# Ordering the two readers of the mixer's PSUM tile `ps_r` in the software-pipelined first layer (LayerNorm 2 on ScalarE, residual sum on VectorE)

A Trainium2 kernel in raw Bass, reviewed for correctness before it was run.

## The reference

~~~python
import numpy as np
import jax
import jax.numpy as jnp
def _softmax(x, axis=-1):
    return jax.nn.softmax(x, axis=axis)
def _gelu(x):
    return jax.nn.gelu(x, approximate=True)
def _silu(x):
    return jax.nn.silu(x)
def _sigmoid(x):
    return jax.nn.sigmoid(x)
def _layernorm(x, axis=-1, eps=1e-05):
    m = jnp.mean(x, axis=axis, keepdims=True)
    v = jnp.var(x, axis=axis, keepdims=True)
    return (x - m) / jnp.sqrt(v + eps)
def _scatter_add(tgt, idx, src, axis=0):
    return tgt.at[idx].add(src)
def _segment_sum(src, seg, n):
    return jax.ops.segment_sum(src, seg, n)
kernel_name = 'mk_conv_preact_d2_conv_nhwc384_r2_5b3025'
def setup_inputs(seed: int=0):
    np.random.seed(seed)
    _w = jnp.asarray
    def _rec_inputs():
        import jax
        import jax.numpy as jnp
        _gk = jax.random.key(seed)
        x = -0.000357 + 1 * jax.random.normal(jax.random.fold_in(_gk, 1), (16, 56, 56, 192), jnp.float32)
        return x
    x = _rec_inputs()
    def _L0_conv_setup():
        import jax, jax.numpy as jnp
        import numpy as np
        WS = 7
        EPS = 1e-05
        def _ln(x, w, b):
            mu = jnp.mean(x, axis=-1, keepdims=True)
            var = jnp.mean((x - mu) ** 2, axis=-1, keepdims=True)
            return (x - mu) / jnp.sqrt(var + EPS) * w + b
        def _mamba(xw, A, Bm, Cm):
            xB = xw @ Bm
            xs = jnp.swapaxes(xB, 0, 1)
            def step(h, xb):
                h = xb + h @ A
                return (h, h)
            h0 = jnp.zeros_like(xs[0])
            _, hs = jax.lax.scan(step, h0, xs)
            h = jnp.swapaxes(hs, 0, 1)
            return h @ Cm
        key = jax.random.key(seed)
        ks = jax.random.split(key, 12)
        dim = 192
        hid = 4 * dim
        s = 1.0 / np.sqrt(dim)
        d = {}
        d['x'] = jax.random.normal(ks[0], (16, 56, 56, dim), jnp.float32)
        d['A'] = jax.random.normal(ks[1], (dim, dim), jnp.float32) * (1.0 / dim)
        d['Bm'] = jax.random.normal(ks[2], (dim, dim), jnp.float32) * s
        d['Cm'] = jax.random.normal(ks[3], (dim, dim), jnp.float32) * s
        d['ln1_w'] = jnp.ones((dim,), jnp.float32)
        d['ln1_b'] = jnp.zeros((dim,), jnp.float32)
        d['ln2_w'] = jnp.ones((dim,), jnp.float32)
        d['ln2_b'] = jnp.zeros((dim,), jnp.float32)
        d['W1'] = jax.random.normal(ks[4], (dim, hid), jnp.float32) * s
        d['b1'] = jnp.zeros((hid,), jnp.float32)
        d['W2'] = jax.random.normal(ks[5], (hid, dim), jnp.float32) * (1.0 / np.sqrt(hid))
        d['b2'] = jnp.zeros((dim,), jnp.float32)
        return d
    _L0_conv_all = _L0_conv_setup()
    _L0_conv_in = {k: v for k, v in _L0_conv_all.items() if k in ('A', 'Bm', 'Cm', 'ln1_w', 'ln1_b', 'ln2_w', 'ln2_b', 'W1', 'b1', 'W2', 'b2')}
    del _L0_conv_all
    def _L1_conv_setup():
        import jax, jax.numpy as jnp
        import numpy as np
        WH, WW = (7, 7)
        S0, S1 = (3, 3)
        NH = 12
        C = 192
        def _rel_pos_index(wh, ww):
            coords = np.stack(np.meshgrid(np.arange(wh), np.arange(ww), indexing='ij')).reshape(2, -1)
            rel = coords[:, :, None] - coords[:, None, :]
            rel = rel.transpose(1, 2, 0).astype(np.int64)
            rel[..., 0] += wh - 1
            rel[..., 1] += ww - 1
            rel[..., 0] *= 2 * ww - 1
            return rel.sum(-1)
        def _shift_mask(ph, pw, wh, ww, s0, s1):
            img = np.zeros((ph, pw), dtype=np.float32)
            cnt = 0
            for hs in ((0, ph - wh), (ph - wh, ph - s0), (ph - s0, ph)):
                for ws in ((0, pw - ww), (pw - ww, pw - s1), (pw - s1, pw)):
                    img[hs[0]:hs[1], ws[0]:ws[1]] = cnt
                    cnt += 1
            win = img.reshape(ph // wh, wh, pw // ww, ww).transpose(0, 2, 1, 3).reshape(-1, wh * ww)
            diff = win[:, None, :] - win[:, :, None]
            return np.where(diff != 0, -100.0, 0.0).astype(np.float32)
        key = jax.random.key(seed)
        ks = jax.random.split(key, 6)
        return {'x': jax.random.normal(ks[0], (32, 56, 56, C), jnp.float32), 'qkv_w': jax.random.normal(ks[1], (3 * C, C), jnp.float32) * 0.02, 'qkv_b': jax.random.normal(ks[2], (3 * C,), jnp.float32) * 0.02, 'proj_w': jax.random.normal(ks[3], (C, C), jnp.float32) * 0.02, 'proj_b': jax.random.normal(ks[4], (C,), jnp.float32) * 0.02, 'rpb_table': jax.random.normal(ks[5], ((2 * WH - 1) * (2 * WW - 1), NH), jnp.float32) * 0.02}
    _L1_conv_all = _L1_conv_setup()
    _L1_conv_in = {k: v for k, v in _L1_conv_all.items() if k in ('qkv_w', 'qkv_b', 'proj_w', 'proj_b', 'rpb_table')}
    del _L1_conv_all
    return {'x': x, 'L0_conv_A': _L0_conv_in['A'], 'L0_conv_Bm': _L0_conv_in['Bm'], 'L0_conv_Cm': _L0_conv_in['Cm'], 'L0_conv_ln1_w': _L0_conv_in['ln1_w'], 'L0_conv_ln1_b': _L0_conv_in['ln1_b'], 'L0_conv_ln2_w': _L0_conv_in['ln2_w'], 'L0_conv_ln2_b': _L0_conv_in['ln2_b'], 'L0_conv_W1': _L0_conv_in['W1'], 'L0_conv_b1': _L0_conv_in['b1'], 'L0_conv_W2': _L0_conv_in['W2'], 'L0_conv_b2': _L0_conv_in['b2'], 'L1_conv_qkv_w': _L1_conv_in['qkv_w'], 'L1_conv_qkv_b': _L1_conv_in['qkv_b'], 'L1_conv_proj_w': _L1_conv_in['proj_w'], 'L1_conv_proj_b': _L1_conv_in['proj_b'], 'L1_conv_rpb_table': _L1_conv_in['rpb_table']}
def reference(x, L0_conv_A, L0_conv_Bm, L0_conv_Cm, L0_conv_ln1_w, L0_conv_ln1_b, L0_conv_ln2_w, L0_conv_ln2_b, L0_conv_W1, L0_conv_b1, L0_conv_W2, L0_conv_b2, L1_conv_qkv_w, L1_conv_qkv_b, L1_conv_proj_w, L1_conv_proj_b, L1_conv_rpb_table):
    import jax
    import jax.numpy as jnp
    def _L0_conv_ref(x, A, Bm, Cm, ln1_w, ln1_b, ln2_w, ln2_b, W1, b1, W2, b2):
        import jax, jax.numpy as jnp
        import numpy as np
        WS = 7
        EPS = 1e-05
        def _ln(x, w, b):
            mu = jnp.mean(x, axis=-1, keepdims=True)
            var = jnp.mean((x - mu) ** 2, axis=-1, keepdims=True)
            return (x - mu) / jnp.sqrt(var + EPS) * w + b
        def _mamba(xw, A, Bm, Cm):
            xB = xw @ Bm
            xs = jnp.swapaxes(xB, 0, 1)
            def step(h, xb):
                h = xb + h @ A
                return (h, h)
            h0 = jnp.zeros_like(xs[0])
            _, hs = jax.lax.scan(step, h0, xs)
            h = jnp.swapaxes(hs, 0, 1)
            return h @ Cm
        Bn, H, W, C = x.shape
        ws = WS
        w = x.reshape(Bn, H // ws, ws, W // ws, ws, C)
        w = w.transpose(0, 1, 3, 2, 4, 5).reshape(-1, ws * ws, C)
        w = _ln(w, ln1_w, ln1_b)
        w = _mamba(w, A, Bm, Cm)
        xr = w.reshape(Bn, H // ws, W // ws, ws, ws, C)
        xr = xr.transpose(0, 1, 3, 2, 4, 5).reshape(Bn, H, W, C)
        y = _ln(xr, ln2_w, ln2_b)
        y = jax.nn.gelu(y @ W1 + b1, approximate=False) @ W2 + b2
        return xr + y
    def _L1_conv_ref(x, qkv_w, qkv_b, proj_w, proj_b, rpb_table):
        import jax, jax.numpy as jnp
        import numpy as np
        WH, WW = (7, 7)
        S0, S1 = (3, 3)
        NH = 12
        C = 192
        def _rel_pos_index(wh, ww):
            coords = np.stack(np.meshgrid(np.arange(wh), np.arange(ww), indexing='ij')).reshape(2, -1)
            rel = coords[:, :, None] - coords[:, None, :]
            rel = rel.transpose(1, 2, 0).astype(np.int64)
            rel[..., 0] += wh - 1
            rel[..., 1] += ww - 1
            rel[..., 0] *= 2 * ww - 1
            return rel.sum(-1)
        def _shift_mask(ph, pw, wh, ww, s0, s1):
            img = np.zeros((ph, pw), dtype=np.float32)
            cnt = 0
            for hs in ((0, ph - wh), (ph - wh, ph - s0), (ph - s0, ph)):
                for ws in ((0, pw - ww), (pw - ww, pw - s1), (pw - s1, pw)):
                    img[hs[0]:hs[1], ws[0]:ws[1]] = cnt
                    cnt += 1
            win = img.reshape(ph // wh, wh, pw // ww, ww).transpose(0, 2, 1, 3).reshape(-1, wh * ww)
            diff = win[:, None, :] - win[:, :, None]
            return np.where(diff != 0, -100.0, 0.0).astype(np.float32)
        b, h, w, c = x.shape
        pad_b, pad_r = (-h % WH, -w % WW)
        x = jnp.pad(x, ((0, 0), (0, pad_b), (0, pad_r), (0, 0)))
        ph, pw = (h + pad_b, w + pad_r)
        s0 = 0 if WH >= ph else S0
        s1 = 0 if WW >= pw else S1
        if s0 + s1 > 0:
            x = jnp.roll(x, (-s0, -s1), axis=(1, 2))
        nwh, nww = (ph // WH, pw // WW)
        nw = nwh * nww
        N = WH * WW
        hd = c // NH
        xw = x.reshape(b, nwh, WH, nww, WW, c).transpose(0, 1, 3, 2, 4, 5).reshape(b * nw, N, c)
        qkv = xw @ qkv_w.T + qkv_b
        qkv = qkv.reshape(b * nw, N, 3, NH, hd).transpose(2, 0, 3, 1, 4)
        q, k, v = (qkv[0] * hd ** (-0.5), qkv[1], qkv[2])
        attn = jnp.einsum('bhnd,bhmd->bhnm', q, k)
        rel_idx = _rel_pos_index(WH, WW)
        bias = rpb_table[rel_idx.reshape(-1)].reshape(N, N, NH).transpose(2, 0, 1)
        attn = attn + bias[None]
        if s0 + s1 > 0:
            mask = jnp.asarray(_shift_mask(ph, pw, WH, WW, s0, s1))
            attn = attn.reshape(b, nw, NH, N, N) + mask[None, :, None]
            attn = attn.reshape(b * nw, NH, N, N)
        attn = jax.nn.softmax(attn, axis=-1)
        out = jnp.einsum('bhnm,bhmd->bhnd', attn, v).transpose(0, 2, 1, 3).reshape(b * nw, N, c)
        out = out @ proj_w.T + proj_b
        out = out.reshape(b, nwh, nww, WH, WW, c).transpose(0, 1, 3, 2, 4, 5).reshape(b, ph, pw, c)
        if s0 + s1 > 0:
            out = jnp.roll(out, (s0, s1), axis=(1, 2))
        return out[:, :h, :w, :]
    def _gn(v, G=32, eps=1e-05):
        B_, H_, W_, C_ = v.shape
        g = v.reshape(B_, H_, W_, G, C_ // G)
        m = jnp.mean(g, axis=(1, 2, 4), keepdims=True)
        s = jnp.var(g, axis=(1, 2, 4), keepdims=True)
        return ((g - m) / jnp.sqrt(s + eps)).reshape(v.shape)
    def _ln_c(v, eps=1e-06):
        m = jnp.mean(v, axis=-1, keepdims=True)
        s = jnp.var(v, axis=-1, keepdims=True)
        return (v - m) / jnp.sqrt(s + eps)
    def _ln_t(v, eps=1e-05):
        m = jnp.mean(v, axis=-1, keepdims=True)
        s = jnp.var(v, axis=-1, keepdims=True)
        return (v - m) / jnp.sqrt(s + eps)
    def _to_tokens(v):
        B_, H_, W_, C_ = v.shape
        return v.reshape(B_, H_ * W_, C_)
    def _from_tokens(t, like):
        return t.reshape(like.shape)
    x = x + _L0_conv_ref(_gn(x), L0_conv_A, L0_conv_Bm, L0_conv_Cm, L0_conv_ln1_w, L0_conv_ln1_b, L0_conv_ln2_w, L0_conv_ln2_b, L0_conv_W1, L0_conv_b1, L0_conv_W2, L0_conv_b2)
    x = x + _L1_conv_ref(_gn(x), L1_conv_qkv_w, L1_conv_qkv_b, L1_conv_proj_w, L1_conv_proj_b, L1_conv_rpb_table)
    return x
_drawn_inputs = setup_inputs
def setup_inputs(seed=0):
    import zlib
    import numpy as np
    out = dict(_drawn_inputs(seed))
    spreads = {'L0_conv_ln1_w': (1.0, 0.2),
     'L0_conv_ln1_b': (0.0, 0.1),
     'L0_conv_ln2_w': (1.0, 0.2),
     'L0_conv_ln2_b': (0.0, 0.1),
     'L0_conv_b1': (0.0, 0.1),
     'L0_conv_b2': (0.0, 0.1)}
    factors = {'L1_conv_qkv_w': 4.542,
     'L1_conv_qkv_b': 8.0,
     'L1_conv_proj_w': 4.567,
     'L1_conv_proj_b': 4.679,
     'L1_conv_rpb_table': 8.0}
    for name, (base, spread) in spreads.items():
        noise = np.random.default_rng([zlib.crc32(name.encode()), seed]).standard_normal(out[name].shape)
        drawn = base * np.exp(spread * noise) if base else spread * noise
        out[name] = jnp.asarray(drawn.astype(out[name].dtype))
    for name, factor in factors.items():
        out[name] = (out[name] * factor).astype(out[name].dtype)
    return out
~~~

## The kernel before

This version failed with a data race:

~~~text
PsumBankConflict: PSUM bank conflict (core 0): Activation READ(ps_r) and the earlier DVE READ(ps_r) both use PSUM bank 4, partitions 0-31, and nothing orders them: the earlier instruction is DVE instruction #319 and engine Activation is only synchronized with DVE instructions through #316. Two engines may not access one 2048-byte PSUM bank within the same 32-partition quadrant at the same time, reads included and whether or not their bytes overlap (here partitions 0-127 on DVE and 0-127 on Activation): the bank is one single-ported RAM per partition and the hardware does not arbitrate. On trn2 the NEFF runs to completion and NRT reports TRAINIUM_NC_ERROR_TYPE_PSUM_COLLISION (NRT_EXEC_COMPLETED_WITH_ERR, code 1004), a colliding read can return corrupted data and a colliding Activation or DVE write is mostly dropped; measured for every pairing of a PE write, an Activation read or write and a DVE read or write in one block, clean across quadrants and across banks. Order the two with a semaphore wait, or put them on different banks. (neuron-cc's scheduler fences such pairs, in a pass concourse does not run; Tile serializes the accesses to each PSUM bank.)
Prior Instruction I-1590 : DVE TensorTensor wait:S[residual_ready]>=1 out=[dt.float32@res0_set:[[768, 128], [1, 768]]] in=[dt.float32@ps_r_set:[[1024, 128], [512, 2], [1, 384]], dt.float32@res0_set:[[768, 128], [1, 768]]] op=AluOpType.add  update:S[residual_summed]++1
[cut]
~~~

Parts that the change does not touch are left out, as marked.

~~~python
from contextlib import ExitStack
import numpy as np
import concourse.bass as bass
from concourse import mybir
fp32 = mybir.dt.float32
f32r = mybir.dt.float32r
ALU = mybir.AluOpType
ACT = mybir.ActivationFunctionType
AX = mybir.AxisListType
IMGS, SIDE, C = 16, 56, 192
WS = 7
CELLS = SIDE // WS
WINS = CELLS * CELLS
T = WS * WS
SHIFT = 3
GROUPS, CG = 32, C // 32
HID = 4 * C
HEADS, HD = 12, 16
P = 128
CB = C - P
JP = HEADS // 2
NT = IMGS // 2
TPC = 4
CHUNKS = NT // TPC
NTOK = TPC * P
FT = HID // P
STEPS = T * CHUNKS
GN_EPS = LN_EPS = 1e-5
UNITS = CELLS * IMGS
SLOT = 64
UP = CELLS // 2
CROW = CELLS + 2
# ... lines 33 to 38 left out
def build(nc, x, A, Bm, Cm, ln1, ln2, W1, b1, W2, b2,
          qkvT, qkv_b, projT, proj_b, rpb, image_mean, identity, onehot, shift_mask, out):
    top = ExitStack()
    def sem(name):
        return top.enter_context(nc.semaphore(name))
    with top:
        x1_cells = nc.dram_tensor("x1_cells", [CROW, IMGS, CROW, T, C], fp32).ap()
        gn2_rows = nc.dram_tensor("gn2_rows", [IMGS, 2, C], fp32).ap()
        TH = P // GROUPS
        def keep(name, shape):
            return top.enter_context(nc.sbuf_tensor(name, shape, fp32))
# ... lines 50 to 54 left out
        class Split:
            def __init__(self, ctx, name, cols, beside=0):
                self.cols, self.beside = cols, beside
                self.parts = [ctx.enter_context(nc.sbuf_tensor(f"{name}_{k}", [P, cols + beside * (k[-1] == "i")], f32r))
# ... lines 59 to 73 left out
        with ExitStack() as ctx:
            def sb(name, shape, dt=fp32, where=ctx):
                return where.enter_context(nc.sbuf_tensor(name, shape, dt))
            def ps(name, shape, where=ctx):
                return where.enter_context(nc.psum_tensor(name, shape, fp32))
            R1 = sb("R1", [P, NT, C])
            M1 = sb("M1", [P, NT, C])
            W_B, W_A = (Split(ctx, name, C, CB) for name in ("wB", "wA"))
            W_C = Split(ctx, "wC", C)
# ... lines 83 to 88 left out
            WEIGHT_LOADS = 11
            with ExitStack() as pre:
                XS = 3
# ... lines 92 to 169 left out
                        last.then_inc(s_bn, 1)
                    dve.wait_ge(s_bn, NT)
                    per = T * CG / 2
                    link(dve.tensor_tensor(pm[:, 0, :], st[:, :, 1], st[:, :, 4], ALU.add))
                    link(dve.tensor_tensor(sq[:, 0, :], st[:, :, 1], st[:, :, 1], ALU.mult))
                    link(dve.tensor_tensor(sq[:, 1, :], st[:, :, 4], st[:, :, 4], ALU.mult))
                    link(dve.tensor_tensor(sq[:, 0, :], sq[:, 0, :], sq[:, 1, :], ALU.add))
                    link(dve.tensor_tensor(sq[:, 1, :], st[:, :, 2], st[:, :, 5], ALU.add))
                    link(dve.scalar_tensor_tensor(out=pm[:, 1, :], in0=sq[:, 1, :], scalar=1.0 / per,
                                                  in1=sq[:, 0, :], op0=ALU.mult, op1=ALU.add))
                    dve.wait_ge(s_sum, 1)
                    dve.tensor_copy(hbias[:, 0:1], ps_g[:, 0:1])
                    dve.tensor_copy(hbias[0:CB, 1:2], ps_g[0:CB, 1:2])
                    link(dve.tensor_tensor(b1f[:, :], ps_g[:, 8:8 + FT], b1c[:, :], ALU.add))
                    dve.wait_ge(s_sum, 2)
                    sums = ps_h[:, 0:8].rearrange("p (a h q) -> p a h q", a=2, h=2)
                    link(dve.tensor_scalar(gmean[:, :, :], sums[:, 0], 0.5, None, ALU.mult))
                    link(dve.tensor_tensor(gtab[:, 1, :, :], gmean[:, :, :], gmean[:, :, :], ALU.mult))
                    dve.scalar_tensor_tensor(out=gvar[:, :, :], in0=sums[:, 1], scalar=0.5,
                                             in1=gtab[:, 1, :, :], op0=ALU.mult, op1=ALU.subtract).then_inc(s_tab, 1)
                    dve.wait_ge(s_tab, 1)
                    link(dve.tensor_scalar(gvar[:, :, :], gvar[:, :, :], GN_EPS, None, ALU.add))
                    dve.wait_ge(s_pow, 1)
                    link(dve.tensor_tensor(gtab[:, 1, :, :], gmean[:, :, :], gtab[:, 0, :, :], ALU.mult))
                    link(dve.tensor_copy(gwide[:, :, :], gtab[:, :, :, :].rearrange("p a h q -> p (a h q)")
                                         .unsqueeze(2).to_broadcast([P, 8, WINS])))
                    dve.wait_ge(s_sum, 3)
                    for a, tab in enumerate((R1, M1)):
                        last = dve.tensor_copy(tab[:, :, :].rearrange("p k (g e) -> p (k g) e", e=CG),
                                               ps_g[:, 256 * a:256 * (a + 1)].unsqueeze(2)
                                               .to_broadcast([P, NT * GROUPS, CG]))
                    link(last)
                @block.tensor
                def _(pe):
                    pe.wait_ge(s_w, 16 * WEIGHT_LOADS)
                    rows = (P, CB)
                    for m in range(2):
                        for t in range(2):
                            pe.matmul(ps_g[0:rows[m], m:m + 1], raw_B[0:rows[t], t, P * m:P * m + rows[m]],
                                      l1[0:rows[t], t, 1:2], start=(t == 0), stop=(t == 1))
                    for f in range(FT):
                        for t in range(2):
                            last = pe.matmul(ps_g[:, 8 + f:9 + f], raw_1[0:rows[t], t, P * f:P * (f + 1)],
                                             l2[0:rows[t], t, 1:2], start=(t == 0), stop=(t == 1))
                    last.then_inc(s_sum, 1)
                    pe.wait_ge(s_fold, 7)
                    for a in range(2):
                        for h in range(2):
                            last = pe.matmul(ps_h[:, 4 * a + 2 * h:4 * a + 2 * h + 2],
                                             pm[:, a, P * h:P * (h + 1)], img_mean[:, :], start=True, stop=True)
                    last.then_inc(s_sum, 1)
                    pe.wait_ge(s_fold, 13)
                    for a in range(2):
                        for h in range(2):
                            last = pe.matmul(ps_g[:, 256 * a + P * h:256 * a + P * (h + 1)],
                                             gwide[:, 4 * a + 2 * h:4 * a + 2 * h + 2, :].rearrange("p q w -> p (q w)"),
                                             ident[:, :], start=True, stop=True)
                    last.then_inc(s_sum, 1)
            xt = [sb(f"xt{b}", [P, TPC, C]) for b in range(2)]
            res = [sb(f"res{b}", [P, TPC, C]) for b in range(2)]
            xn = [sb(f"xn{b}", [P, TPC, C]) for b in range(2)]
            x1 = [sb(f"x1{b}", [P, TPC, C]) for b in range(2)]
            xn_hi = [sb(f"xn_hi{b}", [P, 2, NTOK], f32r) for b in range(2)]
            xn_lo = [sb(f"xn_lo{b}", [P, NTOK], f32r) for b in range(2)]
            h_hi = [sb(f"h_hi{b}", [P, 2, NTOK], f32r) for b in range(2)]
            h_lo = [sb(f"h_lo{b}", [P, NTOK], f32r) for b in range(2)]
            h_low, h_b = sb("h_low", [P, NTOK]), sb("h_b", [P, NTOK])
            yb = sb("yb", [P, TPC, C])
            y_hi, y_lo = sb("y_hi", [P, 2, NTOK], f32r), sb("y_lo", [P, NTOK], f32r)
            gF = [sb(f"gF{b}", [P, NTOK]) for b in range(4)]
            g_hi, g_lo = (sb(name, [P, FT, NTOK], f32r) for name in ("g_hi", "g_lo"))
            LO_DVE, LO_POOL = (0, 1, 4, 5), (2, 3)
            x1sq = sb("x1sq", [P, TPC, C])
            s6a, s6b = sb("s6a", [P, TPC, 6]), sb("s6b", [P, TPC, 6])
            mva, mvb = sb("mva", [P, TPC, 2]), sb("mvb", [P, TPC, 2])
            vea, veb = sb("vea", [P, TPC]), sb("veb", [P, TPC])
            rsa, rsb = sb("rsa", [P, TPC]), sb("rsb", [P, TPC])
            nma, nmb = sb("nma", [P, TPC]), sb("nmb", [P, TPC])
            ofa, ofb = sb("ofa", [P, TPC]), sb("ofb", [P, TPC])
            ps_h = ps("ps_h", [P, 2, 512])
            ps_g = ps("ps_g", [P, 2, 512])
            ps_r = ps("ps_r", [P, 2, 512])
            ps_o = ps("ps_o", [P, 2, 512])
            def tok(t):
                return t[:, :, 0:2 * C]
            def tok_tile(t, k):
                return t[:, k // 2, (k % 2) * C:(k % 2 + 1) * C]
            def two(t):
                return t[:, :, :].rearrange("p (a b) c -> p a (b c)", b=2)
            s_init = sem("init_done")
            s_x = [sem(f"x_loaded{b}") for b in range(2)]
            s_gs, s_gn = sem("gn_scaled"), sem("gn_done")
            s_st1, s_ag1, s_ve1 = sem("ln1_stats"), sem("ln1_aggregated"), sem("ln1_var_eps")
            s_rs1, s_of1, s_xn = sem("ln1_rstd"), sem("ln1_offset"), sem("xn_ready")
            s_t1, s_xh, s_xl = sem("xn_transposed"), sem("xn_hi_ready"), sem("xn_lo_ready")
            s_scan, s_hc, s_hb, s_hh, s_hl = sem("scan_summed"), sem("h_b_low_copied"), sem("h_b_summed"), sem("h_hi_ready"), sem("h_lo_ready")
            s_cm, s_res, s_rsum = sem("mixed"), sem("residual_ready"), sem("residual_summed")
            s_st2, s_ag2, s_ve2 = sem("ln2_stats"), sem("ln2_aggregated"), sem("ln2_var_eps")
            s_rs2, s_of2, s_y = sem("ln2_rstd"), sem("ln2_offset"), sem("y_ready")
            s_t2, s_yh, s_yl = sem("y_transposed"), sem("y_hi_ready"), sem("y_lo_ready")
            s_w1, s_gelu = sem("hidden_summed"), sem("hidden_ready")
            s_gh, s_gld, s_glp = sem("hidden_hi_ready"), sem("hidden_lo_ready_dve"), sem("hidden_lo_ready_pool")
            s_w2a, s_w2 = sem("mlp_first_half_summed"), sem("mlp_summed")
            s_xa, s_x1a, s_xb, s_x1 = (sem("x1_first_half_upper"), sem("x1_first_half_ready"),
                                       sem("x1_second_half_upper"), sem("x1_ready"))
            s_sq, s_acc1, s_acc2 = sem("x1_squared"), sem("x1_accumulated"), sem("x1_squares_accumulated")
            s_st = [sem(f"x1_stored{b}") for b in range(2)]
            STORES = 16 * 2 * (TPC + 3)
            def slots(engine, slot):
                for n in range(-2, 4):
                    slot(n // 2, n % 2)
                with engine.Fori(2, T - 1) as t:
                    slot(t, 0)
                    slot(t, 1)
                for n in range(STEPS - 2, STEPS + 1):
                    slot(n // 2, n % 2)
            def there(n):
                return not isinstance(n, int) or 0 <= n < STEPS
            block = ctx.enter_context(nc.Block())
            @block.sync
            def _(sp):
                def slot(t, c):
                    n = CHUNKS * t + c
                    if there(n + 2):
                        upto(sp, s_res, n + 1)
                        sp.dma_start(xt[c][:, :, :],
                                     x[TPC * c:TPC * (c + 1), :, bass.ds(t + 1, 1), :]
                                     .rearrange("k p t c -> p k (t c)")).then_inc(s_x[c], 16)
                    if there(n - 1):
                        d, u = (1 - c), (t if c else t - 1)
                        i = u // WS
                        a, b = (WS + SHIFT - 1 - i) // WS, (WS + SHIFT - 1 - u % WS) // WS
                        sp.wait_ge(s_init, 1)
                        sp.wait_ge(s_x1, n)
                        for q in range(2):
                            imgs = slice(2 * TPC * d + q, 2 * TPC * (d + 1), 2)
                            base = q * WINS
                            rows, cols = bass.ds(1 - a, CELLS), bass.ds(1 - b, CELLS)
                            row, col = bass.ds(CELLS + 1 - a, 1), bass.ds(CELLS + 1 - b, 1)
                            parts = [(x1[d][base:base + WINS, k, :],
                                      x1_cells[rows, imgs.start + 2 * k, cols, bass.ds(u, 1), :]
                                      .rearrange("r w t c -> r w (t c)")) for k in range(TPC)]
                            parts += [(x1[d][base:base + CELLS, :, :],
                                       x1_cells[row, imgs, cols, bass.ds(u, 1), :]
                                       .rearrange("r k w t c -> (r w) k (t c)")),
                                      (x1[d][base:base + WINS:CELLS, :, :],
                                       x1_cells[rows, imgs, col, bass.ds(u, 1), :]
                                       .rearrange("r k w t c -> (r w) k (t c)")),
                                      (x1[d][base:base + 1, :, :],
                                       x1_cells[row, imgs, col, bass.ds(u, 1), :]
                                       .rearrange("r k w t c -> (r w) k (t c)"))]
                            for src, dst in parts:
                                sp.dma_start(dst, src).then_inc(s_st[d], 16)
                slots(sp, slot)
                for d in range(2):
                    sp.wait_ge(s_st[d], STORES * T)
            @block.scalar
            def _(act):
                act.wait_ge(s_init, 1)
                def upper_parts(hi, full):
                    act.activation(hi[:, 0, :], full[:, 0, :], ACT.Copy)
                    return act.activation(hi[0:CB, 1, :], full[0:CB, 1, :], ACT.Copy)
                def slot(t, c):
                    n = CHUNKS * t + c
                    if there(n + 1):
                        d = 1 - c
                        act.wait_ge(s_scan, n + 2)
                        upto(act, s_cm, n)
                        act.activation(h_low[0:CB, :], ps_h[CB:P, 1, :], ACT.Copy).then_inc(s_hc, 1)
                        act.activation(h_hi[d][:, 0, :], ps_h[:, 0, :], ACT.Identity, bias=hbias[:, 0:1])
                    if there(n):
                        act.wait_ge(s_t2, n + 1)
                        upper_parts(y_hi, ps_g).then_inc(s_yh, 1)
                    if there(n + 2):
                        act.wait_ge(s_of1, n + 3)
                        for k in range(TPC):
                            last = act.activation(xn[c][:, k, :], xn[c][:, k, :], ACT.Identity,
                                                  bias=ofa[:, k:k + 1], scale=rsa[:, k:k + 1])
                        last.then_inc(s_xn, 1)
                    if there(n + 1):
                        act.wait_ge(s_hb, n + 2)
                        act.activation(h_hi[d][0:CB, 1, :], h_b[0:CB, :], ACT.Copy).then_inc(s_hh, 1)
                    if there(n):
                        for f in range(FT):
                            act.wait_ge(s_w1, FT * n + f + 1)
                            if f == 0:
                                upto(act, s_w2, n)
                            elif f >= 4:
                                act.wait_ge(s_gld, len(LO_DVE) * n + LO_DVE.index(f - 4) + 1)
                            act.activation(gF[f % 4][:, :], ps_g[:, f % 2, :], ACT.Gelu,
                                           bias=b1f[:, f:f + 1]).then_inc(s_gelu, 1)
                            for g in range(max(f - 1, 0), f + (f == FT - 1)):
                                act.wait_ge(s_gelu, FT * n + g + 1)
                                act.activation(g_hi[:, g, :], gF[g % 4][:, :], ACT.Copy).then_inc(s_gh, 1)
                    if there(n + 2):
                        act.wait_ge(s_t1, n + 3)
                        upto(act, s_scan, n + 1)
                        upper_parts(xn_hi[c], ps_h).then_inc(s_xh, 1)
                    if there(n + 1):
                        act.wait_ge(s_of2, n + 2)
                        upto(act, s_t2, n + 1)
                        for k in range(TPC):
                            last = act.activation(yb[:, k, :], tok_tile(ps_r, k), ACT.Identity,
                                                  bias=ofb[:, k:k + 1], scale=rsb[:, k:k + 1])
                        last.then_inc(s_y, 1)
                slots(act, slot)
            @block.gpsimd
            def _(pool):
                for c in range(2):
                    pool.memset(h_hi[c][:, :, :].bitcast(fp32), 0.0)
                    last = pool.memset(h_lo[c][:, :].bitcast(fp32), 0.0)
                last.then_inc(s_init, 1)
                def slot(t, c):
                    n = CHUNKS * t + c
                    if there(n + 1):
                        d = 1 - c
                        pool.wait_ge(s_gs, n + 2)
                        upto(pool, s_x1, n)
                        pool.tensor_tensor(res[d][:, :, :], xt[d][:, :, :],
                                           b2b[:, :].unsqueeze(1).to_broadcast([P, TPC, C]),
                                           ALU.add).then_inc(s_res, 1)
                    if there(n + 2):
                        pool.wait_ge(s_ve1, n + 3)
                        pool.tensor_tensor(rsa[:, :], vea[:, :], neg_half[:, :], ALU.pow).then_inc(s_rs1, 1)
                        pool.wait_ge(s_rs1, n + 3)
                        pool.tensor_tensor(ofa[:, :], nma[:, :], rsa[:, :], ALU.mult).then_inc(s_of1, 1)
                    if there(n):
                        for f in LO_POOL:
                            pool.wait_ge(s_gh, FT * n + f + 1)
                            pool.tensor_tensor(g_lo[:, f, :], gF[f % 4][:, :], g_hi[:, f, :], ALU.subtract)\
                                .then_inc(s_glp, 1)
                    if there(n + 1):
                        pool.wait_ge(s_ve2, n + 2)
                        pool.tensor_tensor(rsb[:, :], veb[:, :], neg_half[:, :], ALU.pow).then_inc(s_rs2, 1)
                        pool.wait_ge(s_rs2, n + 2)
                        pool.tensor_tensor(ofb[:, :], nmb[:, :], rsb[:, :], ALU.mult).then_inc(s_of2, 1)
                    if there(n - 1):
                        d = 1 - c
                        pool.wait_ge(s_x1, n)
                        upto(pool, s_acc2, n - 1)
                        upto(pool, s_acc1, n - 1)
                        pool.tensor_tensor(x1sq[:, :, :], x1[d][:, :, :], x1[d][:, :, :], ALU.mult).then_inc(s_sq, 1)
                        a = acc_x[:, TPC * d:TPC * (d + 1), :]
                        pool.tensor_tensor(a, a, x1[d][:, :, :], ALU.add).then_inc(s_acc1, 1)
                        pool.wait_ge(s_sq, n)
                        a = acc_x2[:, TPC * d:TPC * (d + 1), :]
                        pool.tensor_tensor(a, a, x1sq[:, :, :], ALU.add).then_inc(s_acc2, 1)
                slots(pool, slot)
            @block.vector
            def _(dve):
                def lower_parts(hi, lo, full):
                    for k, rows, dst in ((0, P, lo[:, :]), (1, CB, hi[CB:P, 1, :])):
                        last = dve.tensor_tensor(dst, full[0:rows, k, :], hi[0:rows, k, :], ALU.subtract)
                    return last
                def x1_half(b, half, partial, count):
                    tiles = slice(2 * half, 2 * half + 2)
                    dve.tensor_tensor(x1[b][:, tiles, :], ps_o[:, :, 0:C], res[b][:, tiles, :],
                                      ALU.add).then_inc(partial, 1)
                    dve.wait_ge(partial, count)
                    return dve.tensor_tensor(x1[b][:, tiles, :], ps_o[:, :, C:2 * C], x1[b][:, tiles, :], ALU.add)
                def slot(t, c):
                    n = CHUNKS * t + c
                    if there(n + 2):
                        dve.wait_ge(s_x[c], 16 * (t + 2))
                        upto(dve, s_t1, n + 1)
                        r = slice(TPC * c, TPC * (c + 1))
                        dve.tensor_tensor(xn[c][:, :, :], xt[c][:, :, :], R1[:, r, :], ALU.mult).then_inc(s_gs, 1)
                        dve.wait_ge(s_gs, n + 3)
                        dve.tensor_tensor(xn[c][:, :, :], xn[c][:, :, :], M1[:, r, :],
                                          ALU.subtract).then_inc(s_gn, 1)
                    if there(n + 2):
                        dve.wait_ge(s_gn, n + 3)
                        for k in range(TPC):
                            last = dve.bn_stats(s6a[:, k, :], xn[c][:, k, :])
                        last.then_inc(s_st1, 1)
                        dve.wait_ge(s_w, 16 * WEIGHT_LOADS)
                        dve.wait_ge(s_st1, n + 3)
                        for k in range(TPC):
                            last = dve.bn_aggr(mva[:, k, :], s6a[:, k, :])
                        last.then_inc(s_ag1, 1)
                        dve.wait_ge(s_ag1, n + 3)
                        dve.tensor_scalar(nma[:, :], mva[:, :, 0], -1.0, None, ALU.mult)
                        dve.tensor_scalar(vea[:, :], mva[:, :, 1], LN_EPS, None, ALU.add).then_inc(s_ve1, 1)
                    if there(n):
                        dve.wait_ge(s_yh, n + 1)
                        lower_parts(y_hi, y_lo, ps_g).then_inc(s_yl, 1)
                    if there(n + 1):
                        d = 1 - c
                        dve.wait_ge(s_hc, n + 2)
                        dve.scalar_tensor_tensor(out=h_b[0:CB, :], in0=ps_h[0:CB, 1, :], scalar=hbias[0:CB, 1:2],
                                                 in1=h_low[0:CB, :], op0=ALU.add, op1=ALU.add).then_inc(s_hb, 1)
                        dve.wait_ge(s_hh, n + 2)
                        dve.scalar_tensor_tensor(out=h_lo[d][:, :], in0=ps_h[:, 0, :], scalar=hbias[:, 0:1],
                                                 in1=h_hi[d][:, 0, :], op0=ALU.add, op1=ALU.subtract)
                        dve.tensor_tensor(h_hi[d][CB:P, 1, :], h_b[0:CB, :], h_hi[d][0:CB, 1, :],
                                          ALU.subtract).then_inc(s_hl, 1)
                    if there(n - 1):
                        dve.wait_ge(s_w2, n)
                        x1_half(1 - c, 1, s_xb, n).then_inc(s_x1, 1)
                    if there(n):
                        for f in LO_DVE[:2]:
                            dve.wait_ge(s_gh, FT * n + f + 1)
                            dve.tensor_tensor(g_lo[:, f, :], gF[f % 4][:, :], g_hi[:, f, :], ALU.subtract)\
                                .then_inc(s_gld, 1)
                    if there(n):
                        for f in LO_DVE[2:]:
                            dve.wait_ge(s_gh, FT * n + f + 1)
                            dve.tensor_tensor(g_lo[:, f, :], gF[f % 4][:, :], g_hi[:, f, :], ALU.subtract)\
                                .then_inc(s_gld, 1)
                    if there(n + 1):
                        d = 1 - c
                        dve.wait_ge(s_cm, n + 2)
                        for k in range(TPC):
                            last = dve.bn_stats(s6b[:, k, :], tok_tile(ps_r, k))
                        last.then_inc(s_st2, 1)
                        dve.wait_ge(s_w, 16 * WEIGHT_LOADS)
                        dve.wait_ge(s_st2, n + 2)
                        for k in range(TPC):
                            last = dve.bn_aggr(mvb[:, k, :], s6b[:, k, :])
                        last.then_inc(s_ag2, 1)
                        dve.wait_ge(s_ag2, n + 2)
                        dve.tensor_scalar(nmb[:, :], mvb[:, :, 0], -1.0, None, ALU.mult)
                        dve.tensor_scalar(veb[:, :], mvb[:, :, 1], LN_EPS, None, ALU.add).then_inc(s_ve2, 1)
                    if there(n + 2):
                        dve.wait_ge(s_xh, n + 3)
                        lower_parts(xn_hi[c], xn_lo[c], ps_h).then_inc(s_xl, 1)
                    if there(n + 1):
                        d = 1 - c
                        dve.wait_ge(s_res, n + 2)
                        dve.tensor_tensor(two(res[d]), tok(ps_r), two(res[d]), ALU.add).then_inc(s_rsum, 1)
                    if there(n):
                        dve.wait_ge(s_w2a, n + 1)
                        if not isinstance(n, int) or n >= 2:
                            dve.wait_ge(s_acc2, n - 1)
                            dve.wait_ge(s_st[c], STORES * t)
                        x1_half(c, 0, s_xa, n + 1).then_inc(s_x1a, 1)
                slots(dve, slot)
            @block.tensor
            def _(pe):
                pe.wait_ge(s_init, 1)
                def transposes(dst, src):
                    for k in range(TPC):
                        pe.transpose(dst[:, 0, P * k:P * (k + 1)], src[:, k, 0:P], ident[:, :])
                    for k in range(TPC):
                        last = pe.transpose(dst[0:CB, 1, P * k:P * (k + 1)], src[:, k, P:C], ident[:, :])
                    return last
                def second_layer(half):
                    for k in (2 * half, 2 * half + 1):
                        for f in range(FT):
                            both = (ps_o[:, k % 2, 0:2 * C], g_hi, w2[:, f, :, :].rearrange("p a c -> p (a c)"))
                            upper = (ps_o[:, k % 2, 0:C], g_lo, w2[:, f, 0, :])
                            terms = (upper, both) if f == FT - 1 else (both, upper)
                            for i, (dst, g, w) in enumerate(terms):
                                last = pe.matmul(dst, g[:, f, P * k:P * (k + 1)], w,
                                                 start=(f == 0 and i == 0), stop=(f == FT - 1 and i == 1))
                    return last
                def slot(t, c):
                    n = CHUNKS * t + c
                    if there(n + 1):
                        d = 1 - c
                        pe.wait_ge(s_xl, n + 2)
                        upto(pe, s_hl, n)
                        first = slice(0, P)
                        for m, terms in enumerate(((*W_B.terms(xn_hi[d], xn_lo[d], first),
                                                    *W_A.terms(h_hi[d], h_lo[d], first)),
                                                   (*W_B.packed_terms(xn_hi[d], xn_lo[d]),
                                                    *W_A.packed_terms(h_hi[d], h_lo[d])))):
                            for k, (w, v) in enumerate(terms):
                                last = pe.matmul(ps_h[:, m, :], w, v, start=(k == 0), stop=(k == len(terms) - 1))
                        last.then_inc(s_scan, 1)
                    if there(n):
                        pe.wait_ge(s_y, n + 1)
                        upto(pe, s_gelu, FT * n)
                        transposes(ps_g, yb).then_inc(s_t2, 1)
                    if there(n - 1):
                        pe.wait_ge(s_x1a, n)
                        second_layer(1).then_inc(s_w2, 1)
                    if there(n):
                        pe.wait_ge(s_yl, n + 1)
                        for f in range(FT):
                            if f >= 2:
                                pe.wait_ge(s_gelu, FT * n + f - 1)
                            terms = W_1.terms(y_hi, y_lo, slice(P * f, P * (f + 1)))
                            for k, (w, v) in enumerate(terms):
                                last = pe.matmul(ps_g[:, f % 2, :], w, v, start=(k == 0), stop=(k == len(terms) - 1))
                            last.then_inc(s_w1, 1)
                    if there(n + 1):
                        d = 1 - c
                        pe.wait_ge(s_hl, n + 2)
                        upto(pe, s_y, n + 1)
                        upto(pe, s_rsum, n + 1)
                        for k in range(TPC):
                            terms = W_C.terms(h_hi[d], h_lo[d], slice(0, C), lambda v: v[:, P * k:P * (k + 1)])
                            for i, (w, v) in enumerate(terms):
                                last = pe.matmul(tok_tile(ps_r, k), v, w, start=(i == 0), stop=(i == len(terms) - 1))
                        last.then_inc(s_cm, 1)
                    if there(n + 2):
                        pe.wait_ge(s_xn, n + 3)
                        upto(pe, s_hl, n + 2)
                        transposes(ps_h, xn[c]).then_inc(s_t1, 1)
                    if there(n):
# ... lines 571 to 575 left out
        bias_tab = [[top.enter_context(nc.sbuf_tensor(f"bias_{r}{k}", [P, HEADS, T], fp32)) for k in range(2)]
                    for r in range(2)]
        with ExitStack() as ctx:
            def sb(name, shape, dt=fp32):
                return ctx.enter_context(nc.sbuf_tensor(name, shape, dt))
            def ps(name, shape):
                return ctx.enter_context(nc.psum_tensor(name, shape, fp32))
            NG = NT * GROUPS
            RPB = (2 * WS - 1) ** 2
# ... lines 585 to 592 left out
            MB = 512 // HEADS
# ... lines 594 to 596 left out
            NW = 2 * UP
            T2 = 2 * T
            UW = UP * T2
            PA = P // (2 * HD)
            JB = JP // 2
            HB = HEADS // 3
            QB = 256
            W_QKV = Split(ctx, "wqkv", 3 * C)
# ... lines 605 to 614 left out
            Q = [sb(f"Q{b}", [P, 2, NW, SLOT]) for b in range(2)]
            K = sb("K", [P, 2, NW, T])
            Kp = [sb(f"Kp{b}", [P, 2, HB, NW, T]) for b in range(2)]
            V = sb("V", [P, UP, C])
            Vx = [sb(f"Vx{b}", [P, NW, 2 * HD * JP]) for b in range(2)]
            L = [sb(f"L{b}", [P, HEADS, T]) for b in range(UP)]
            E = [sb(f"E{b}", [P, HEADS, T]) for b in range(UP)]
# ... lines 622 to 624 left out
            PT = [sb(f"PT{b}", [P, JP, T2]) for b in range(2)]
# ... lines 626 to 659 left out
            LOADS = 1 + 1
            WEIGHT_LOADS3 = 5
            K_SPREADS = HEADS
            V_SPREADS = 2 * 2
# ... lines 664 to 1129 left out
def kernel(**inputs):
# ... lines 1131 to 1154 left out
    args = {n: nc.dram_tensor("in_" + n, a.shape, fp32, kind="ExternalInput").ap() for n, a in arrays.items()}
    out = nc.dram_tensor("out", (UNITS, UP, 2, T, C), fp32, kind="ExternalOutput").ap()
# ... lines 1157 to 1160 left out
~~~

## The change

Each pipeline step leaves the mixed tokens of one chunk in `ps_r`. VectorE takes LayerNorm statistics from it and adds it into `res`, and ScalarE normalises it into `yb` for the MLP. The change makes ScalarE also wait for the residual sum, `s_rsum`, before it reads `ps_r`, so that the two engines never read the same PSUM banks at the same time. The rest of the five-engine pipeline over 98 steps stays as it was.

~~~diff
--- before.py
+++ after.py
@@ -366,8 +366,9 @@
                         upto(act, s_scan, n + 1)
                         upper_parts(xn_hi[c], ps_h).then_inc(s_xh, 1)
                     if there(n + 1):
                         act.wait_ge(s_of2, n + 2)
+                        act.wait_ge(s_rsum, n + 2)
                         upto(act, s_t2, n + 1)
                         for k in range(TPC):
                             last = act.activation(yb[:, k, :], tok_tile(ps_r, k), ACT.Identity,
                                                   bias=ofb[:, k:k + 1], scale=rsb[:, k:k + 1])
~~~

## The check

The check is the build for the chip, then a run in the instruction-level simulator with its race detector on. The run must end, and the outputs must be finite and agree with the reference within bounds. The ways it can end:

A. it passes
B. a data race: two accesses to the same memory (SBUF, PSUM or DRAM) that nothing orders, a PSUM bank conflict among them
C. a semaphore race: a wait that different increments can meet, or an increment or clear that is not ordered with a wait and can change what the wait sees
D. deadlock or hang: instructions wait on each other for ever, whether the build finds the cycle, the simulator stops, or the run times out
E. NaN or inf turns up in an output or on the way
F. wrong values: finite, but they differ from the reference by more than the check allows
G. a read of memory that was never written or still holds another tile's data, or an access out of bounds
H. the build refuses the kernel: no space, an operand or instruction that the hardware rules do not allow, or a check of the builder such as low-precision accumulation
I. the chip stops the program with an error

## The review, before the run

**The new wait.** `act.wait_ge(s_rsum, n + 2)` in slot n is met by VectorE's `tensor_tensor(two(res[d]), tok(ps_r), ...)` in the same slot. The first such add is at n = -1 and gives count 1 = n + 2, so the counts agree. That add needs `s_xh >= n + 3`, which ScalarE raises just before the new wait, and `s_res >= n + 2` from GpSimd. The wait closes no cycle by itself.

**`ps_r`.**
- Statistics before normalisation: `s_st2`, `s_ve2`, `s_of2`.
- Residual add before normalisation: the new wait. The reported bank conflict at n = -1 is gone.
- Next matmul after both readers: `upto(pe, s_y, n + 1)` and `upto(pe, s_rsum, n + 1)`. Safe.

**Other buffers.**
- `ps_h`: the ScalarE read of bank 1 ends before `s_hc`, and `h_hi` and `h_lo` are ordered by `s_hh`. Safe.
- `ps_g`: transposes wait on `s_gelu`, and VectorE waits on `s_yh`. Safe.
- `res` read by `x1_half(c, 0, ...)` after the residual add: ordered through PE's wait on `s_rsum` and then `s_cm`, and in the last slot, which has neither, through ScalarE's new wait on `s_rsum` and then `s_y`, `s_t2` and `s_yh`. Safe.
- `xt` reload: `upto(sp, s_res, n + 1)`, and GpSimd itself waits on `s_gs`. Safe.
- `yb`: `upto(act, s_t2, n + 1)`. Safe.
- Numerics and shapes are untouched by the change.

**Least trusted place: GpSimd's first block in the slot.** It writes `res[d]` for chunk n + 1 behind `upto(pool, s_x1, n)`. The body of `upto` is not shown, but every use fits a `wait_ge` that is skipped for counts of zero or less. The wait is needed: `res[d]` last held chunk n - 1, whose second half is read by `x1_half(1 - c, 1, s_xb, n).then_inc(s_x1, 1)` on VectorE in the same slot n.

At n = -1 and n = 0 the count is not positive, so there is no wait. The earlier failure was at n = -1 (`S[residual_ready]>=1`), so that run says nothing about later slots.

Slot n = 1, engine by engine:
- GpSimd waits for `s_x1 >= 1`. Behind it in program order stands the block that raises `s_of1` to 4.
- ScalarE does the `h_low` copy (`s_hc` = 3) and `y_hi`, then stops at `act.wait_ge(s_of1, n + 3)`, which is 4. Slots -2 to 0 gave only 3. The fourth comes from GpSimd's slot 1, behind its blocked wait.
- VectorE finishes the group norm and LayerNorm 1 statistics (`s_ve1` = 4), `y_lo` and `h_b` (`s_hb` = 3), then stops at `dve.wait_ge(s_hh, n + 2)`, which is 3. Slots -1 and 0 gave 2. The third is ScalarE's `h_hi[d][0:CB, 1, :]` copy, which stands after its blocked `s_of1` wait.
- The only increment that raises `s_x1` to 1 is VectorE's `x1_half` of slot 1, after that `s_hh` wait.

So GpSimd waits for VectorE, VectorE for ScalarE, and ScalarE for GpSimd. TensorE cannot break the ring: its second-layer half can raise `s_w2`, but VectorE never reaches that wait. The queues are in order, so nothing later can overtake. The added line neither causes nor removes this ring; it lets execution get as far as slot 1.

Slots -2, -1 and 0 were traced and all their waits are met. No unordered access was found before the stop.

A repair would put the `s_of1` block ahead of the `res` block on GpSimd, or VectorE's second `x1_half` ahead of its `s_hh` wait.

Chances: A 7%, B 7%, C 1%, D 81%, E 1%, F 2%, G 0.5%, H 0.5%, I 0%.

Forecast: D

## The result

The version deadlocked.

~~~text
DeadlockException: Deadlock detected!
simulate(): machine quiescent with 67 timeline(s) still parked — deadlock:
  core 0 I-1361: parked on SemWait { wait: SyncWait { sync_type: semaphore, id: 152, ant_name: Some("x1_ready"), wait_mode: sem_ge_imm, wait_value: Some(1), wait_reg: None }, receive_overhead_ns: 35 }
  core 0 I-1363: parked on DeviceAcquire { device: Engine { engine: Pool, component: WAIT_STAGE }, role: OTHER, parts: DeviceParts { mask: 65535, mode: 0 } }
  core 0 I-1365: parked on DeviceAcquire { device: Engine { engine: Pool, component: WAIT_STAGE }, role: OTHER, parts: DeviceParts { mask: 65535, mode: 0 } }
  core 0 I-1367: parked on DeviceAcquire { device: Engine { engine: Pool, component: WAIT_STAGE }, role: OTHER, parts: DeviceParts { mask: 65535, mode: 0 } }
  core 0 I-1369: parked on DeviceAcquire { device: Engine { engine: Pool, component: WAIT_STAGE }, role: OTHER, parts: DeviceParts { mask: 65535, mode: 0 } }
  core 0 I-1371: parked on DeviceAcquire { device: Engine { engine: Pool, component: WAIT_STAGE }, role: OTHER, parts: DeviceParts { mask: 65535, mode: 0 } }
  core 0 I-1373: parked on DeviceAcquire { device: Engine { engine: Pool, component: WAIT_STAGE }, role: OTHER, parts: DeviceParts { mask: 65535, mode: 0 } }
  core 0 I-1375: parked on DeviceAcquire { device: Engine { engine: Pool, component: WAIT_STAGE }, role: OTHER, parts: DeviceParts { mask: 65535, mode: 0 } }
  core 0 I-1376: parked on DeviceAcquire { device: Engine { engine: Pool, component: WAIT_STAGE }, role: OTHER, parts: DeviceParts { mask: 65535, mode: 0 } }
  core 0 I-1682: parked on SemWait { wait: SyncWait { sync_type: semaphore, id: 128, ant_name: Some("h_hi_ready"), wait_mode: sem_ge_imm, wait_value: Some(3), wait_reg: None }, receive_overhead_ns: 7 }
  core 0 I-1683: parked on DeviceAcquire { device: Engine { engine: DVE, component: WAIT_STAGE }, role: OTHER, parts: DeviceParts { mask: 65535, mode: 0 } }
  core 0 I-1685: parked on DeviceAcquire { device: Engine { engine: DVE, component: WAIT_STAGE }, role: OTHER, parts: DeviceParts { mask: 65535, mode: 0 } }
  core 0 I-1687: parked on DeviceAcquire { device: Engine { engine: DVE, component: WAIT_STAGE }, role: OTHER, parts: DeviceParts { mask: 65535, mode: 0 } }
  core 0 I-1689: parked on DeviceAcquire { device: Engine { engine: DVE, component: WAIT_STAGE }, role: OTHER, parts: DeviceParts { mask: 65535, mode: 0 } }
  core 0 I-1691: parked on DeviceAcquire { device: Engine { engine: DVE, component: WAIT_STAGE }, role: OTHER, parts: DeviceParts { mask: 65535, mode: 0 } }
[cut]
~~~

## The repair

A later version passed the same check. Against the failing version:

~~~diff
--- before.py
+++ after.py
@@ -376,30 +376,30 @@
                 slots(act, slot)
             @block.gpsimd
             def _(pool):
                 for c in range(2):
                     pool.memset(h_hi[c][:, :, :].bitcast(fp32), 0.0)
                     last = pool.memset(h_lo[c][:, :].bitcast(fp32), 0.0)
                 last.then_inc(s_init, 1)
                 def slot(t, c):
                     n = CHUNKS * t + c
+                    if there(n + 2):
+                        pool.wait_ge(s_ve1, n + 3)
+                        pool.tensor_tensor(rsa[:, :], vea[:, :], neg_half[:, :], ALU.pow).then_inc(s_rs1, 1)
+                        pool.wait_ge(s_rs1, n + 3)
+                        pool.tensor_tensor(ofa[:, :], nma[:, :], rsa[:, :], ALU.mult).then_inc(s_of1, 1)
                     if there(n + 1):
                         d = 1 - c
                         pool.wait_ge(s_gs, n + 2)
                         upto(pool, s_x1, n)
                         pool.tensor_tensor(res[d][:, :, :], xt[d][:, :, :],
                                            b2b[:, :].unsqueeze(1).to_broadcast([P, TPC, C]),
                                            ALU.add).then_inc(s_res, 1)
-                    if there(n + 2):
-                        pool.wait_ge(s_ve1, n + 3)
-                        pool.tensor_tensor(rsa[:, :], vea[:, :], neg_half[:, :], ALU.pow).then_inc(s_rs1, 1)
-                        pool.wait_ge(s_rs1, n + 3)
-                        pool.tensor_tensor(ofa[:, :], nma[:, :], rsa[:, :], ALU.mult).then_inc(s_of1, 1)
                     if there(n):
                         for f in LO_POOL:
                             pool.wait_ge(s_gh, FT * n + f + 1)
                             pool.tensor_tensor(g_lo[:, f, :], gF[f % 4][:, :], g_hi[:, f, :], ALU.subtract)\
                                 .then_inc(s_glp, 1)
                     if there(n + 1):
                         pool.wait_ge(s_ve2, n + 2)
                         pool.tensor_tensor(rsb[:, :], veb[:, :], neg_half[:, :], ALU.pow).then_inc(s_rs2, 1)
                         pool.wait_ge(s_rs2, n + 2)
~~~

## Which parts matter

Each of these was run through the same check:

- only the part of the repair at lines 385 to 385 (from `if there(n + 1):`) of the failing version: failed with a data race ("RaceCondition: Single-core race (core 0) / WRITE(rsa) without proper synchronization with prior op READ(rsa) which is Pool instruction #28, but this WRITE is only synchronized with Pool instructions through #27. / Prior Instruction I-1334 :  PL TensorTensor wait:S[ln1_rstd]>=1 out=[dt.float32@ofa_set:[[4, 128], [1, 4]]] in=[dt.float32@nma_set:[[4, 128], [1, 4]], dt.float32@rsa_set:[[4, 128], [1, 4]]] op=AluOpType.mult  update:S[ln1_offset]++1")
- only the part of the repair at lines 392 to 396 (from `if there(n + 2):`) of the failing version: deadlocked, as before

## Why

**The fault.** The fault is the order of blocks in GpSimd's `slot`. The block that fills `res[d]` starts with `pool.wait_ge(s_gs, n + 2)` and `upto(pool, s_x1, n)`. The LayerNorm 1 block that ends in `.then_inc(s_of1, 1)` stands after it in the same in-order stream.

The ring closes at n = 1, the first slot where the count handed to that wait is positive. The body of `upto` is left out, but the log shows a wait on `x1_ready` for the value 1, which fits.

**Each engine in slot 1, in code order.**

- **GpSimd:** `pool.wait_ge(s_gs, n + 2)` and `upto(pool, s_x1, n)` come first, and the second needs `s_x1` = 1. The fourth `s_of1` increment comes after them. Slots -2, -1 and 0 gave three.
- **ScalarE:** the copy that raises `s_hc` and the `y_hi` copies come first. Then `act.wait_ge(s_of1, n + 3)` needs 4. The `h_hi[d][0:CB, 1, :]` copy that raises `s_hh` comes after that wait.
- **VectorE:** the LayerNorm 1 statistics come first, then `h_b`. Then `dve.wait_ge(s_hh, n + 2)` needs 3, and slots -1 and 0 gave two. `x1_half(1 - c, 1, s_xb, n).then_inc(s_x1, 1)`, which would raise `s_x1` to 1, comes after that wait.

So GpSimd waits for VectorE, VectorE for ScalarE, and ScalarE for GpSimd. The log shows two of the three edges: `x1_ready` at 1, and `h_hi_ready` at 3, which is n + 2 for n = 1. The instructions parked on the Pool and DVE wait stages stand behind them in those queues. No ScalarE entry is in the printed part of the log, so its `s_of1` wait is read from the code.

**The added line.** In ScalarE's slot 1, `act.wait_ge(s_rsum, n + 2)` comes after the `s_of1` wait, so it is not reached there and is not part of the ring. The ring's lines are the same in the version before, which stopped earlier: its conflict followed `residual_ready` at 1, which is n = -1. That the earlier version would have hung in slot 1 with the bank conflict ignored is not run.

**The repair.** It moves the `s_of1` block ahead of the `res` block on GpSimd. Now all the block needs from another engine is `s_ve1` = 4, which VectorE raises before its `s_hh` wait. `s_of1` reaches 4, ScalarE goes on to the `h_hi` copy, `s_hh` reaches 3, VectorE reaches `x1_half`, and `s_x1` reaches 1. Only then does GpSimd fill `res[d]`. The wait on `s_x1`, which guards the reuse of `res[d]`, is kept, so this is a cure. The later version passed.

**The parts.** The repair is one move, and its halves make no sense alone.

- With the insertion only, the block stands twice. In slot -2, where `there(n + 1)` is false, the second `pow` into `rsa` follows directly on the first copy's multiply that reads `rsa`. That is the reported race: the prior instruction waits on `ln1_rstd` at 1, which is n + 3 for n = -2. That run stops before slot 1, so it says nothing about the ring.
- With the removal only, no printed line raises `s_of1`, so by the code ScalarE would stop at its first wait on it, in slot -2. That run's tool text is not shown.

**Not settled.** The log does not name the engine of the `x1_ready` waiter. SyncE's `sp.wait_ge(s_x1, n)` also asks for 1 in slot 1. The Pool instructions queued right after it point to GpSimd.

## On a chip

The fault would also hang a chip: three in-order queues each wait for a semaphore increment that stands behind another queue's blocked wait, so the run would end in a timeout. This rests on the code and on the Trainium skill, page "Debugging Trainium Hangs", which lists unsatisfiable semaphore waits among the causes of hangs; no run on a chip is shown.

## The review in hindsight

The review was right in letter and in cause. It asked why `upto(pool, s_x1, n)` had not yet been exercised: its count is not positive at n = -1 and n = 0, and the earlier failure came at n = -1. It then wrote out slot n = 1 for each engine, with the counts that the semaphores of the ring called for and the lines that would raise them. That gave `s_x1` at 1 and `s_hh` at 3, the two values in the log.

It also kept the new line apart from the fault: "The added line neither causes nor removes this ring". The first repair it offered is the one that passed. The second, moving VectorE's second `x1_half` ahead of its `s_hh` wait, is not run. No real flaw shows.

## What to carry to other kernels

When a change removes an early failure, trace the first later trip in which a conditional wait becomes active: the earlier run says nothing about it. For each engine, list in code order what stands before and after every blocking wait, and follow each missing increment to the wait it stands behind; a return to the start, where no other line can raise the missing counts, is a deadlock. A wait that guards the reuse of a buffer can stay correct and still be placed too early, ahead of an increment that its own release depends on; here moving that increment ahead of the wait cured it. The move had to be made whole: inserting the block without removing the old copy raced, and removing it without inserting deadlocked.
